# A change to a kernel

A Trainium2 kernel in raw Bass. Each change is traced through the code before it is run; then its result is given, and at the end why.

## The inputs

The reference program's inputs, by name, type and shape:

~~~text
x: float32 [64, 32, 256]
ctx_1024: float32 [64, 257, 256]
L0_xattn_Wk: float32 [256, 256]
L0_xattn_Wv: float32 [256, 256]
L0_xattn_bv: float32 [256]
L0_xattn_Wq: float32 [256, 256]
L0_xattn_bq: float32 [256]
L0_xattn_Wo: float32 [256, 256]
L0_xattn_bo: float32 [256]
L0_attn_w_qkv: float32 [256, 3072]
L0_attn_w_gate: float32 [256, 1024]
L0_attn_w_out: float32 [1024, 256]
L0_ffn_gate_w: float32 [8, 256]
L0_ffn_w1: float32 [8, 1024, 256]
L0_ffn_w2: float32 [8, 256, 1024]
L0_ffn_w3: float32 [8, 1024, 256]
~~~

## The kernel

This version passes the check below. Parts that the changes do not touch are left out, as marked.

~~~python
from contextlib import ExitStack
import numpy as np
import concourse.bass as bass
from concourse import mybir
F32 = mybir.dt.float32
F32R = mybir.dt.float32r
F16 = mybir.dt.float16
I32 = mybir.dt.int32
U32 = mybir.dt.uint32
ALU = mybir.AluOpType
ACT = mybir.ActivationFunctionType
AX = mybir.AxisListType
P = 128
B, T, D = 64, 32, 256
S = 257
DC = D // P
BT = P // T
NT = B // BT
KC = S // P
H, HD = 16, 64
HF = H * HD
FC = HF // P
# ... lines 23 to 64 left out
def wait(eng, sem, value):
    if isinstance(value, int) and value <= 0:
        return
    eng.wait_ge(sem, value)
# ... lines 69 to 81 left out
def build(nc, ctx, a, out):
# ... lines 83 to 112 left out
    w_out_hi = nc.alloc_sbuf_tensor_at("w_out_hi", [P, FC, D], F32R, offset=at["low"])
    w_out = place("w_out", [P, FC, D])
# ... lines 115 to 147 left out
    qkT = place("qkT", [P, 2, DC, P])
    mx = place("mx", [P, 2, 1])
    nmx = place("nmx", [P, 2, 1])
    rs = place("rs", [P, 2, 1])
    rrs = place("rrs", [P, 2, 1])
    prob = place("prob", [P, 2, S + 3])
    p_last = place("p_last", [P, 2, BT])
    pT = place("pT", [P, 2, KC, P])
    pTl = place("pTl", [BT, 2, P])
    cn = place("cn", [P, D])
    cT = place("cT", [P, DC, P])
    zero = place("zero", [P, D])
    assert at["low"] <= W13_AT and at["late"] <= TOP_ADDR - 2 * DC * 4 * HF * 4, (at, W13_AT)
    at["low"], at["late"] = shared, LATE_AT
    neg = place("neg", [P, 2, 512], where="late")
    ex = place("ex", [P, 2, 512], where="late")
    att = place("att", [P, 2, FC, 2, T], where="late")
    den = place("den", [P, 2, FC * 2 * T], where="late")
    w_out_lo = place("w_out_lo", [P, FC, D], F32R, "late")
    goh = place("goh", [P, FC, 2 * P], F32R, "late")
    assert at["late"] <= TOP_ADDR - 2 * DC * 4 * HF * 4
    SPLIT_AT = W13_AT + EXP_BYTES
    att_hi = nc.alloc_sbuf_tensor_at("att_hi", [P, 2, FC, 2, T], F32R, offset=SPLIT_AT)
    att_lo = nc.alloc_sbuf_tensor_at("att_lo", [P, 2, FC, 2, T], F32R, offset=SPLIT_AT + 4 * 2 * FC * 2 * T)
    twos_r = nc.alloc_sbuf_tensor_at("twos_r", [P, P], F32R, offset=SPLIT_AT + 8 * 2 * FC * 2 * T)
    in_slot = nc.alloc_sbuf_tensor_at("in_slot", [P, NT * TOP, P], F16, offset=at["low"])
    qT = place("qT", [P, FC, 2 * P])
    kT = place("kT", [P, FC, 2 * P])
    in_tile = nc.alloc_sbuf_tensor_at("in_tile", [P, NT * TOP, TW], F32, offset=at["low"])
    cmp2_at = at["low"] + 4 * NT * TOP * TW
    v_sb = place("v_sb", [P, 2, HF])
    what_id = nc.alloc_sbuf_tensor_at("what_id", [P, NT * TOP, TW], F16, offset=at["low"])
    what_w = nc.alloc_sbuf_tensor_at("what_w", [P, NT * TOP, 2, TW], F16, offset=at["low"] + 4 * NT * TOP * TW)
    gol_at = at["low"]
    gol = nc.alloc_sbuf_tensor_at("gol", [P, 2, FC, 2 * P], F32R, offset=at["low"])
    goT = place("goT", [P, 2, FC, 2 * P])
    xT3 = nc.alloc_sbuf_tensor_at("xT3", [P, 2, DC, 2 * P], F32, offset=at["low"])
    apart = nc.alloc_sbuf_tensor_at("apart", [P, 2, 4, P], F32, offset=at["low"])
    xT_hi = place("xT_hi", [P, DC, 2 * P], F32R)
    xT_lo = place("xT_lo", [P, DC, 2 * P], F32R)
    scan = [nc.alloc_sbuf_tensor_at(f"scan{i}", [P, NT + 8, E], F32, offset=at["low"] + i * 4 * (NT + 8) * E) for i in range(2)]
    xn2 = place("xn2", [P, 2, D])
    XN_T = NT - 2 * 2
    xn3_first = nc.alloc_sbuf_tensor_at("xn3_first", [P, XN_T, D], F32, offset=W13_AT)
    xn3_last = nc.alloc_sbuf_tensor_at("xn3_last", [P, NT - XN_T, D], F32, offset=gol_at)
    def xn3(t):
        return xn3_first[:, t, :] if t < XN_T else xn3_last[:, t - XN_T, :]
    def xn3_round(r):
        return xn3_first[:, 2 * r:2 * r + 2, :] if 2 * r < XN_T else xn3_last[:, 2 * r - XN_T:2 * r - XN_T + 2, :]
# ... lines 197 to 203 stand in the diff
    ACT_Q = 4
    mean3 = place("mean3", [P, 2])
    dif3 = place("dif3", [P, 2])
    sum3 = place("sum3", [P, 2])
    sq3 = place("sq3", [P, 2])
    rstd3 = place("rstd3", [P, 2])
    sc_at = at["low"]
    sc = place("sc", [P, NT, E])
    m8 = place("m8", [P, NT, 8])
    i8 = place("i8", [P, NT, 8], U32)
    pick_at = at["low"]
    pick = place("pick", [P, NT * TOP])
    chosen = place("chosen", [P, NT * TOP, E])
    both = place("both", [P, NT, E])
    tiles = [place(f"tiles{i}", [P, 4 + E]) for i in range(2)]
    rank = place("rank", [P, NT * TOP])
    lead = place("lead", [P, NT * TOP])
    inf = place("inf", [P, NT * TOP])
    tilef = place("tilef", [P, NT * TOP])
    dv = place("dv", [P, NT])
    spare = place("spare", [P, SLOT_TILES])
    assert at["low"] <= W13_AT, (at, W13_AT)
    at["low"] = cmp2_at
    e1 = place("e1", [P, NT])
    e1p = place("e1p", [P, NT])
    top_w = place("top_w", [P, NT, TOP])
    w_h = place("w_h", [P, NT * TOP], F16)
    w_d = place("w_d", [P, NT * TOP])
    w_l = place("w_l", [P, NT * TOP], F16)
    cmp = place("cmp", [P, E, MAXT])
    cmp2 = nc.alloc_sbuf_tensor_at("cmp2", [P, SLOT_TILES, E], F32, offset=sc_at)
    assert sc_at + 4 * SLOT_TILES * E <= pick_at
    prod = place("prod", [P, NT * TOP, E])
    pos = place("pos", [P, NT * TOP], I32)
    pos_tile = place("pos_tile", [P, NT * TOP], I32)
    pos_in = place("pos_in", [P, NT * TOP], I32)
    tef = place("tef", [P, SLOT_TILES])
    assert at["low"] <= cmp2_at + 4 * (2 * HF - NT * TOP * TW)
    at["low"] = experts_at
    w_hi = place("w_hi", [P, 6, PC], F32R)
    w_lo = place("w_lo", [P, 6, PC], F32R)
    xh = place("xh", [P, DC, P], F32R)
    xl = place("xl", [P, DC, P], F32R)
    h_sb = place("h_sb", [P, HID])
    hh = place("hh", [P, HC, P], F32R)
    hl = place("hl", [P, HC, P], F32R)
    w2_sb = place("w2_sb", [P, HC, D])
    y_sb = place("y_sb", [P, D])
    xs_sb = place("xs_sb", [P, D])
    assert at["low"] <= W13_AT, (at, W13_AT)
    ps = ctx.enter_context(nc.psum_tensor("ps", [P, 8, 512], F32))
# ... lines 255 to 273 left out
    (a_ln, a_tr, a_hi, a_lo, a_qk, a_neg, a_e, a_qku, a_gt, a_gtu, a_v, a_vu, a_sc, a_att, a_den, a_de, a_rec, a_norm,
     a_num, a_o, a_y, a_x2, a_bn) = (sem("a_" + n) for n in (
         "ln", "tr", "hi", "lo", "qk", "neg", "e", "qk_used", "gate", "gate_used", "v", "v_used", "sc", "att", "den",
         "de", "rec", "norm", "num", "o", "y", "x2", "bn"))
    a_gh, a_gl, a_wh, a_wl, a_wr = (sem("a_" + n) for n in ("gate_hi", "gate_lo", "w_out_hi", "w_out_lo", "w_out_round"))
    (g_part, g_var, g_sq, g_rs, g_ln, g_tr, g_xT, g_mm, g_sc, g_max, g_idx, g_keep) = (sem("g_" + n) for n in (
        "part", "var", "sq", "rs", "ln", "tr", "xT", "mm", "sc", "max", "idx", "keep"))
    r_step, r_d, r_e1, r_both, r_rank, r_id, r_what, r_in, r_rows, r_tab, r_map, r_done, r_w = (
        sem("r_" + n) for n in ("step", "d", "e1", "both", "rank", "id", "what", "in", "rows", "tab", "map", "done", "w"))
# ... lines 283 to 363 left out
    def _(pool):
# ... lines 365 to 377 left out
        for t in range(NT):
            pool.wait_ge(x_ln, t + 1)
            pool.tensor_tensor(x_all[:, t, :], x_all[:, t, :], bias[:, :], ALU.add).then_inc(x_bias, 1)
# ... lines 381 to 386 left out
        for n in range(4):
            pair = lambda t: t[:, 2 * n:2 * n + 2, :].rearrange("p c d -> p (c d)")
            pool.tensor_copy(pair(goh), pair(w_out)).then_inc(a_wh, 1)
            pool.wait_ge(a_wh, n + 1)
            pool.tensor_tensor(pair(w_out_lo), pair(w_out), pair(goh).bitcast(F32), ALU.subtract).then_inc(a_wl, 1)
            pool.wait_ge(a_wl, n + 1)
            pool.tensor_copy(pair(w_out_hi), pair(goh).bitcast(F32)).then_inc(a_wr, 1)
        NR = NT // 2
        def keep_x(r):
            rows = slice(2 * r * P, (2 * r + 2) * P)
            pool.wait_ge(a_x2, r + 1)
            pool.dma_start(out[rows, :].rearrange("(t p) d -> p t d", p=P), x_all[:, 2 * r:2 * r + 2, :]).then_inc(o_init, 16)
        def keep_xn(r):
            rows = slice(2 * r * P, (2 * r + 2) * P)
            pool.wait_ge(g_ln, 2 * r + 2)
            pool.dma_start(xn_d[rows, :].rearrange("(t p) d -> p t d", p=P), xn3_round(r)).then_inc(
# ... lines 403 to 412 left out
        for r in range(NR - 1):
            att_split(r)
            if r < NR - 2:
# ... lines 416 to 418 left out
        for r in range(NR - 2, NR):
            keep_xn(r - 1)
            keep_x(r)
        keep_xn(NR - 1)
# ... lines 423 to 432 left out
        def scatter(t):
# ... lines 434 to 437 left out
            pool.indirect_dma_start(out, bass.IndirectOffsetOnAxis(slot_row[:, t:t + 1], 0), y_sb[:, :], None,
                                    compute_op=ALU.add).then_inc(f_st, 16)
# ... lines 440 to 445 left out
    def _(pe):
        def mm3(dst, l_hi, l_lo, r_hi, r_lo, first, last):
            pe.matmul(dst, l_hi, r_hi, start=first, stop=False)
            pe.matmul(dst, l_hi, r_lo, start=False, stop=False)
            return pe.matmul(dst, l_lo, r_hi, start=False, stop=last)
# ... lines 451 to 553 left out
        NR = NT // 2
        def a_trs(r):
            if not valid(r, NR):
                return
            wait(pe, a_ln, 2 * r + 2)
            wait(pe, a_o, 8 * r - 8)
# ... lines 560 to 564 left out
        def across(bank, f):
            for half in range(2):
                cols = slice(f + half * P, f + (half + 1) * P)
                for dc in range(DC):
                    m = mm3(ps[:, bank, half * 2 * P:(half + 1) * 2 * P], wa_hi[:, dc, cols], wa_lo[:, dc, cols],
                            xT_hi[:, dc, :], xT_lo[:, dc, :], dc == 0, dc == DC - 1)
            return m
        def a_qks(r, ns):
            for n in ns:
                if n < 4:
                    wait(pe, a_vu, 4 * (r - 1) + n + 1)
                else:
                    wait(pe, a_qku, 8 * r + n - 3)
                across(n % 4, (n % 2) * HF + (n // 2) * 2 * P).then_inc(a_qk, 1)
        def a_gates(r, ns=range(4)):
            for n in ns:
                wait(pe, a_qku, 8 * r + n + 5)
                if r == NR - 1 and n == 3:
                    wait(pe, a_vu, 4 * r + 4)
                across(n, 3 * HF + n * 2 * P).then_inc(a_gt, 1)
        def a_values(r, s, js=range(2)):
            for j in js:
                n = 2 * s + j
                wait(pe, a_qku if r == NR - 1 and n == 3 else a_gtu, 8 * r + 8 if r == NR - 1 and n == 3 else 4 * r + n + 1)
                f = 2 * HF + j * 512
                for dc in range(DC):
                    m = mm3(ps[:, n, :], xT_hi[:, dc, s * P:(s + 1) * P], xT_lo[:, dc, s * P:(s + 1) * P],
                            wa_hi[:, dc, f:f + 512], wa_lo[:, dc, f:f + 512], dc == 0, dc == DC - 1)
                m.then_inc(a_v, 1)
        def a_scores(r, s):
            wait(pe, a_qku, 8 * r + 8)
            wait(pe, a_o, 8 * r)
            for c in range(FC):
                for b in range(BT):
                    tok = slice(s * P + b * T, s * P + (b + 1) * T)
                    for h in range(2):
                        rows = slice(h * HD, (h + 1) * HD)
                        m = pe.matmul(ps[b * T:(b + 1) * T, 4 + h, (s * FC + c) * T:(s * FC + c + 1) * T],
                                      kT[rows, c, tok], qT[rows, c, tok], start=True, stop=True,
                                      tile_position=(h * HD, b * T))
            if s == 1:
                m.then_inc(a_sc, 1)
        def a_dens_split(r):
            pe.wait_ge(a_two, 1)
            wait(pe, a_sl, 2 * r + 2)
            for s in range(2):
                rows = lambda t: t[:, s, :, :, :].rearrange("p c h t -> p (c h t)")
                pe.matmul(ps[:, 4 + s, :], twos_r[:, :], rows(att_hi), start=True, stop=False)
                pe.matmul(ps[:, 4 + s, :], twos_r[:, :], rows(att_lo), start=False, stop=True).then_inc(a_den, 1)
        def a_dens(r):
            wait(pe, a_att, 2 * r + 2)
            for s in range(2):
                pe.matmul(ps[:, 4 + s, :], con[:, C_TWOS:C_TWOS + P], att[:, s, :, :, :].rearrange("p c h t -> p (c h t)"),
# ... lines 618 to 624 stand in the diff
                for h in range(2):
                    for b in range(BT):
                        rows = slice(b * T, (b + 1) * T)
                        m = pe.matmul(ps[h * HD:(h + 1) * HD, 4 + b, (s * FC + c) * T:(s * FC + c + 1) * T],
                                      v_sb[rows, s, (2 * c + h) * HD:(2 * c + h + 1) * HD], att[rows, s, c, h, :],
# ... lines 630 to 641 stand in the diff
        def astep(r, u):
            before = valid(r - 1, NR)
            if before:
                wait(pe, a_lo, r + 1)
                a_qks(r, range(0, 4))
                a_dens_split(r - 1)
            a_qks(r, range(4 if before else 6, 8))
            if r == 0:
                pe.wait_ge(s_split_lo, NPIECE)
            a_gates(r, range(4) if r < NR - 1 else range(3))
            if r == NR - 1:
                a_nums(r - 1, 0)
                a_values(r, 0)
# ... lines 655 to 663 stand in the diff
                    a_nums(r - 1, s)
                a_values(r, s)
                if not before and s == 0:
                    a_scores(r, 0)
            a_trs(r + 1)
            if not before:
                a_scores(r, 1)
                return
            for s in range(2):
                a_proj(r - 1, 1 - u, s)
                a_scores(r, s)
        def g_trs(r):
            wait(pe, g_ln, 2 * r + 2)
            wait(pe, a_gtu, 2 * NT)
            wait(pe, g_xT, r - 1)
            for dc in range(DC):
                for s in range(2):
                    m = pe.transpose(ps[:, r % 2, dc * 2 * P + s * P:dc * 2 * P + (s + 1) * P],
                                     xn3(2 * r + s)[:, dc * P:(dc + 1) * P], ident)
# ... lines 683 to 688 stand in the diff
                for dc in range(DC):
                    m = pe.matmul(ps[:, bank, t * E:(t + 1) * E], xT3[:, r % 2, dc, s * P:(s + 1) * P], gw[:, dc, :],
                                  start=dc == 0, stop=dc == DC - 1)
            m.then_inc(g_mm, 1)
        def warm(n):
            for _ in range(n):
                pe.matmul(ps[:, 5, 0:256], ident, con[:, 0:256], start=True, stop=True)
        def ranks():
            pe.wait_ge(r_both, 1)
            pe.matmul(ps[:, 0, 0:NT * E], con[:, C_LOW:C_LOW + P], both[:, :, :].rearrange("p t e -> p (t e)"), start=True, stop=False)
# ... lines 699 to 725 stand in the diff
            warm(6)
            ranks()
            warm(20)
        a_trs(0)
        xstep(NT - 1, 1)
        pe.wait_ge(s_split_lo, NQK)
        wait(pe, a_lo, 1)
        a_qks(0, range(0, 2))
        xstep(NT, 0)
        a_qks(0, range(2, 4))
        xstep(NT + 1, 1)
        a_qks(0, range(4, 6))
        for r in range(NR):
            astep(r, r % 2)
        drain(NR - 1, (NR - 1) % 2)
        for q in (0, 1, 2, 4, 5, 6, 3, 7):
            if q < ACT_Q:
                pe.wait_ge(r_ain, q + 1)
            else:
                pe.wait_ge(r_in, q - ACT_Q + 1)
            pe.wait_ge(r_id, q // 4 + 1)
            for n in range(4 * q, 4 * q + 4):
                m = pe.matmul(ps[:, 6, 0:TW], in_slot[:, n, :], what_id[:, n, :], start=n == 0, stop=n == TOP * NT - 1)
        m.then_inc(r_rows, 1)
        warm(5)
        for q in range(TOP * NT // 4):
            if q % 4 == 0:
                pe.wait_ge(r_what, 2 * (q // 4 + 1))
            for n in range(4 * q, 4 * q + 4):
                m = pe.matmul(ps[:, 7, 0:2 * TW], in_slot[:, n, :], what_w[:, n, :, :].rearrange("p k t -> p (k t)"),
                              start=n == 0, stop=n == TOP * NT - 1)
        m.then_inc(r_tab, 1)
        def xtr(t):
            if not valid(t, SLOT_TILES):
                return
            wait(pe, f_xs, 16 * (t + 1))
            wait(pe, f_xl, t)
            for dc in range(DC):
                m = pe.transpose(ps[:, 6, dc * P:(dc + 1) * P], xs_sb[:, dc * P:(dc + 1) * P], ident)
            m.then_inc(f_xtr, 1)
        def up(t):
            if not valid(t, SLOT_TILES):
                return
            wait(pe, f_xl, t + 1)
            for c in range(4):
                wait(pe, f_silu if c % 2 == 0 else f_h, 2 * t - 1 + c // 2)
                wait(pe, f_ulo, 4 * t + c + 1)
                for dc in range(DC):
                    cols = slice(dc * 512, (dc + 1) * 512)
                    m = mm3(ps[:, c, :], xh[:, dc, :], xl[:, dc, :], w_hi[:, c, cols], w_lo[:, c, cols],
                            dc == 0, dc == DC - 1)
                m.then_inc(f_up, 1)
        def down(t):
# ... lines 779 to 782 left out
            for c in range(HC):
# ... lines 784 to 787 left out
                m = mm3(ps[:, 7, 0:D], hh[:, c, :], hl[:, c, :], w_hi[:, 4 + half_, cols], w_lo[:, 4 + half_, cols],
# ... lines 789 to 813 left out
    def _(act):
# ... lines 815 to 872 left out
        NR = NT // 2
        def a_hi_ev(r):
            if not valid(r, NR):
# ... lines 876 to 880 left out
            for n in ns:
                wait(act, a_qk, 8 * r + n + 1)
                wait(act, a_e, 8 * r + n - 1)
                act.activation(neg[:, n % 2, :], ps[:, n % 4, :], ACT.Relu, scale=-1.0).then_inc(a_neg, 1)
                wait(act, a_neg, 8 * r + n + 1)
                wait(act, a_qku, 8 * r + n - 1)
                act.activation(ex[:, n % 2, :], neg[:, n % 2, :], ACT.Exp, scale=-1.0).then_inc(a_e, 1)
        def pair(t, n):
            return t[:, 2 * n:2 * n + 2, :].rearrange("p c n -> p (c n)")
        def gated_hi(r, u, s):
            wait(act, a_o, 8 * r + 4 * s + 4)
            wait(act, a_y, r)
            rows = slice(s * P, (s + 1) * P)
            for k in range(2):
                cs = slice(4 * k, 4 * k + 4)
                act.activation(goh[:, cs, rows], goT[:, u, cs, rows], ACT.Copy).then_inc(a_gh, 1)
        def den_ev(r):
            for s in range(2):
                wait(act, a_den, 2 * r + s + 1)
                act.activation(den[:, s, :], ps[:, 4 + s, :], ACT.Identity, bias=con[:, C_EPS2:C_EPS2 + 1]).then_inc(a_de, 1)
        def gates(r, u, ns=range(4)):
            for n in ns:
                wait(act, a_gt, 4 * r + n + 1)
                wait(act, a_y, r - 1)
                act.activation(goT[:, u, 2 * n:2 * n + 2, :].rearrange("p c n -> p (c n)"), ps[:, n, :], ACT.Tanh,
                               scale=0.5).then_inc(a_gtu, 1)
        def values(r, s):
            for j in range(2):
                wait(act, a_v, 4 * r + 2 * s + j + 1)
                wait(act, a_num, 2 * (r - 1) + s + 1)
                act.activation(v_sb[:, s, j * 512:(j + 1) * 512], ps[:, 2 * s + j, :], ACT.Copy).then_inc(a_vu, 1)
        def g_sqrt(r):
            if not valid(r, NR):
                return
            wait(act, g_var, r + 1)
            act.activation(rstd3[:, :], rstd3[:, :], ACT.Sqrt, bias=eps[:, 0:1]).then_inc(g_sq, 1)
        def g_xT_ev(r):
            wait(act, g_tr, r + 1)
            wait(act, g_mm, r - 1)
            act.activation(xT3[:, r % 2, :, :], ps[:, r % 2, :].rearrange("p (c d) -> p c d", c=DC), ACT.Copy).then_inc(g_xT, 1)
        def astep(r, u):
            before = valid(r - 1, NR)
            if before:
                elu_parts(r, range(0, 4))
                den_ev(r - 1)
            elu_parts(r, range(4 if before else 6, 8))
            gates(r, u, range(4) if r < NR - 1 else range(3))
            for s in range(2):
                if before:
# ... lines 930 to 935 stand in the diff
                deviation(1, SECOND_LN[1], len(FIRST_LN) + 1)
            g_sqrt(r - 2)
# ... lines 938 to 950 stand in the diff
            g_xT_ev(6)
            g_xT_ev(7)
        def in_slots(qs):
            for k, q in enumerate(qs):
                wait(act, r_ain, k - 1)
                for j in range(4):
                    m = act.activation(apart[:, k % 2, j, :], con[:, C_I128:C_I128 + P], ACT.Abs, scale=-1.0,
                                       bias=inf[:, 4 * q + j:4 * q + j + 1])
                m.then_inc(r_apart, 1)
                act.wait_ge(r_apart, k + 1)
                act.activation(in_slot[:, 4 * q:4 * q + 4, :].rearrange("p n s -> p (n s)"),
                               apart[:, k % 2, :, :].rearrange("p n s -> p (n s)"), ACT.Relu, scale=-1.0, bias=ones[:, 0:1]).then_inc(r_ain, 1)
        a_hi_ev(0)
        xstep(NT - 1, 1)
        elu_parts(0, range(0, 2))
        xstep(NT, 0)
        elu_parts(0, range(2, 6))
        for r in range(NR):
            astep(r, r % 2)
        drain(NR - 1, (NR - 1) % 2)
        act.wait_ge(r_d, 1)
        act.activation(e1[:, :], dv[:, :], ACT.Exp).then_inc(r_e1, 1)
        act.wait_ge(r_inf, 1)
        in_slots(range(ACT_Q))
        def up_hi(t, cs, e):
            if not valid(t, SLOT_TILES):
                return
            for c in cs:
                wait(act, f_up, 4 * (t - 1) + c + 1)
                act.activation(w_hi[:, c, :].rearrange("p (c n) -> p c n", c=DC),
                               w13[:, bass.ds(e, 1), c % 2, :, c // 2 * 512:(c // 2 + 1) * 512].rearrange("p a c n -> p (a c) n"),
                               ACT.Copy).then_inc(f_uhi, 1)
        def down_hi(t):
            if not valid(t, SLOT_TILES):
                return
            for c in range(2):
                wait(act, f_w2[c], 16 * (t + 1))
                wait(act, f_dn, 2 * (t - 1) + c + 1)
                src = w2_sb[:, c * HC // 2:(c + 1) * HC // 2, :].rearrange("p c d -> p (c d)")
                act.activation(w_hi[:, 4 + c, :], src, ACT.Copy).then_inc(f_dhi, 1)
        def silu(t, j):
            if not valid(t, SLOT_TILES):
                return
            wait(act, f_up, 4 * t + 2 * j + 1)
            wait(act, f_t, t)
            act.activation(h_sb[:, j * 512:(j + 1) * 512], ps[:, 2 * j, :], ACT.Silu).then_inc(f_silu, 1)
        def x_hi(t):
            if not valid(t, SLOT_TILES):
                return
# ... lines 1000 to 1038 left out
    def _(dve):
# ... lines 1040 to 1044 left out
        def variance(n, ts, done):
# ... lines 1046 to 1050 left out
            dve.tensor_tensor(mean_, even(1), odd(1), ALU.add).then_inc(s_part, 1)
            dve.tensor_tensor(half_, even(1), odd(1), ALU.subtract).then_inc(s_part, 1)
            dve.tensor_tensor(rstd_, even(2), odd(2), ALU.add).then_inc(s_part, 1)
# ... lines 1054 to 1060 left out
            dve.tensor_tensor(rstd_, rstd_, sq_, ALU.add).then_inc(s_var, 1)
# ... lines 1062 to 1080 left out
        NR = NT // 2
        def a_lns(r):
            if not valid(r, NR):
# ... lines 1084 to 1113 left out
        def x1(t, p):
# ... lines 1115 to 1118 left out
            dve.tensor_tensor(row(t), ps[:, 7, 0:D], row(t), ALU.add).then_inc(x_x1, 1)
# ... lines 1120 to 1126 left out
                variance(1, SECOND_LN[0], x_bn)
            x1(t - 2, p)
            if t == 1:
                inverse(0, FIRST_LN[1], 1)
            if valid(t - 2, NT):
                wait(dve, x_x1, t - 1)
            ln(t + 3, 1 - p)
            if isinstance(t, int) and t == -2:
                quarter(1)
            if isinstance(t, int) and t == -1:
                quarter(2)
                quarter(3)
            if valid(t - 2, NT):
                stats_of(t - 2, 1, x_bn)
        for t in range(-3, NT - 1):
            if t == NT - 2:
                inverse(1, SECOND_LN[0], len(FIRST_LN))
                dve.wait_ge(l_z, 32)
                a_lns(0)
            xstep(t, t % 2)
        def a_lo_ev(r):
            if not valid(r, NR):
                return
            wait(dve, a_hi, r + 1)
            dve.tensor_tensor(xT_lo[:, :, :], ps[:, 7 if r else 2, :].rearrange("p (c d) -> p c d", c=DC), xT_hi[:, :, :].bitcast(F32),
                              ALU.subtract).then_inc(a_lo, 1)
        def masks(r):
            mask = con[:, C_MASK:C_MASK + T].rearrange("p (a b t) -> p a b t", a=1, b=1).to_broadcast([P, 2, FC, T])
            wait(dve, a_sc, r + 1)
            for h in range(2):
                dve.tensor_tensor(att[:, :, :, h, :], ps[:, 4 + h, :].rearrange("p (s c t) -> p s c t", s=2, c=FC), mask,
                                  ALU.mult).then_inc(a_att, 1)
        def elu(r, n):
            if not valid(r, NR):
                return
            wait(dve, a_e, 8 * r + n + 1)
            wait(dve, a_sc, r)
            dst = kT if n % 2 else qT
            dve.scalar_tensor_tensor(dst[:, n // 2 * 2:n // 2 * 2 + 2, :].rearrange("p c n -> p (c n)"), ps[:, n % 4, :], 0.0,
                                     ex[:, n % 2, :], ALU.max, ALU.add).then_inc(a_qku, 1)
        def recip(r, k):
            if not valid(r, NR):
                return
            s, half_ = k // 2, slice(k % 2 * 256, (k % 2 + 1) * 256)
            wait(dve, a_de, 2 * r + s + 1)
            dve.reciprocal(den[:, s, half_], den[:, s, half_]).then_inc(a_rec, 1)
        def norm_att(r, s):
            wait(dve, a_rec, 4 * r + 2 * s + 2)
            a = att[:, s, :, :, :].rearrange("p c h t -> p (c h t)")
# ... lines 1176 to 1181 stand in the diff
                dve.scalar_tensor_tensor(g, g, 1.0, num, ALU.add, ALU.mult).then_inc(a_o, 1)
        def pair(t, n):
            return t[:, 2 * n:2 * n + 2, :].rearrange("p c n -> p (c n)")
        def gated_lo(r, u, s):
            rows = slice(s * P, (s + 1) * P)
            for k in range(2):
                cs = slice(4 * k, 4 * k + 4)
                wait(dve, a_gh, 4 * r + 2 * s + k + 1)
                dve.tensor_tensor(gol[:, u, cs, rows], goT[:, u, cs, rows], goh[:, cs, rows].bitcast(F32),
                                  ALU.subtract).then_inc(a_gl, 1)
# ... lines 1192 to 1198 stand in the diff
            rows = bn6[2][:, 2 * r:2 * r + 2, :]
            wait(dve, a_x2, r + 1)
            for s in range(2):
                stats_of(2 * r + s, 2, a_bn)
            wait(dve, a_bn, 2 * r + 2)
            wait(dve, g_ln, 2 * r)
            dve.tensor_tensor(mean3[:, :], rows[:, :, 1], rows[:, :, 4], ALU.add).then_inc(g_part, 1)
            dve.tensor_tensor(dif3[:, :], rows[:, :, 1], rows[:, :, 4], ALU.subtract).then_inc(g_part, 1)
            dve.tensor_tensor(sum3[:, :], rows[:, :, 2], rows[:, :, 5], ALU.add).then_inc(g_part, 1)
            wait(dve, g_part, 5 * r + 3)
            dve.scalar_tensor_tensor(sq3[:, :], dif3[:, :], 0.25, dif3[:, :], ALU.mult, ALU.mult).then_inc(g_part, 1)
            wait(dve, g_part, 5 * r + 4)
            dve.scalar_tensor_tensor(rstd3[:, :], sum3[:, :], 1.0 / D, sq3[:, :], ALU.mult, ALU.add).then_inc(g_var, 1)
            dve.tensor_scalar(mean3[:, :], mean3[:, :], 0.5, None, ALU.mult).then_inc(g_part, 1)
        def g_lns(r):
            if not valid(r, NR):
                return
            wait(dve, g_sq, r + 1)
            dve.reciprocal(rstd3[:, :], rstd3[:, :]).then_inc(g_rs, 1)
            wait(dve, g_part, 5 * r + 5)
            wait(dve, g_rs, r + 1)
            for s in range(2):
                dve.tensor_scalar(xn3(2 * r + s), x_all[:, 2 * r + s, :], mean3[:, s:s + 1], rstd3[:, s:s + 1],
                                  ALU.subtract, ALU.mult).then_inc(g_ln, 1)
        def astep(r, u):
            before = valid(r - 1, NR)
            if before:
                masks(r - 1)
            if before:
                for n in range(3):
                    elu(r, n)
                recip(r - 1, 0)
                elu(r, 3)
                elu(r, 4)
                recip(r - 1, 1)
                elu(r, 5)
                norm_att(r - 1, 0)
            elu(r, 6)
            if before:
                recip(r - 1, 2)
            elu(r, 7)
            if before:
                recip(r - 1, 3)
                norm_att(r - 1, 1)
            a_lns(r + 1)
            if before:
                for s in range(2):
                    gated(r - 1, 1 - u, s)
                    gated_lo(r - 1, 1 - u, s)
# ... lines 1248 to 1252 left out
            if r == NR - 1:
                return
            g_lns(r - 2)
            if before:
                x2(r - 1)
# ... lines 1258 to 1262 left out
        def top_two(part):
            ts = slice(*PARTS[part])
            n = ts.stop - ts.start
            ns = slice(ts.start * TOP, ts.stop * TOP)
            wait(dve, g_mm, ts.stop // 2)
            dve.tensor_copy(sc[:, ts, :].rearrange("p t e -> p (t e)"), ps[:, LOGIT_BANK[part], ts.start * E:ts.stop * E]).then_inc(g_sc, 1)
            wait(dve, g_sc, part + 1)
            for t in range(ts.start, ts.stop):
                dve.max(m8[:, t, :], sc[:, t, :]).then_inc(g_max, 1)
            wait(dve, g_max, ts.stop)
            for t in range(ts.start, ts.stop):
                dve.max_index(i8[:, t, :], m8[:, t, :], sc[:, t, :]).then_inc(g_idx, 1)
            wait(dve, g_idx, ts.stop)
            link(dve.tensor_copy(pick[:, ns].rearrange("p (t k) -> p t k", k=TOP), i8[:, ts, 0:TOP]))
            link(dve.tensor_tensor(chosen[:, ns, :], pick[:, ns].rearrange("p (n a) -> p n a", a=1).to_broadcast([P, n * TOP, E]),
                                   con[:, C_IOTA:C_IOTA + E].rearrange("p (a e) -> p a e", a=1).to_broadcast([P, n * TOP, E]),
                                   ALU.is_equal))
            by_k = chosen[:, ns, :].rearrange("p (t k) e -> p t k e", k=TOP)
            link(dve.tensor_tensor(both[:, ts, :], by_k[:, :, 0, :], by_k[:, :, 1, :], ALU.add))
        def places():
            dve.wait_ge(r_rank, 1)
            seen = ps[:, 0, 0:NT * E].rearrange("p (t e) -> p t e", e=E)
            by_k = lambda b: b[:, :, :].rearrange("p (t k) e -> p t k e", k=TOP)
            for k in range(TOP):
                link(dve.tensor_tensor(by_k(prod)[:, :, k, :], by_k(chosen)[:, :, k, :], seen, ALU.mult))
            link(dve.reduce_sum(rank[:, :], prod[:, :, :], AX.X))
            link(dve.tensor_copy(pos[:, :], rank[:, :]))
            dve.tensor_scalar(pos_in[:, :], pos[:, :], P - 1, None, ALU.bitwise_and).then_inc(r_step, 1)
            dve.tensor_scalar(pos_tile[:, :], pos[:, :], P.bit_length() - 1, None, ALU.logical_shift_right).then_inc(r_step, 1)
            steps[0] += 2
            dve.wait_ge(r_step, steps[0])
            dve.tensor_copy(inf[:, :], pos_in[:, :]).then_inc(r_inf, 1)
            link(dve.tensor_copy(lead[:, :], pos_tile[:, :]))
            dve.wait_ge(r_inf, 1)
        def in_slots(qs):
            for q in qs:
                dve.tensor_tensor(in_slot[:, 4 * q:4 * q + 4, :],
                                  con[:, C_I128:C_I128 + P].rearrange("p (a s) -> p a s", a=1).to_broadcast([P, 4, P]),
                                  inf[:, 4 * q:4 * q + 4].rearrange("p (n a) -> p n a", a=1).to_broadcast([P, 4, P]),
                                  ALU.is_equal).then_inc(r_in, 1)
        def counts():
            for b in scan:
                link(dve.memset(b[:, 0:8, :], 0.0))
            link(dve.tensor_copy(scan[0][:, 8:8 + LATE_T, :], both[:, 0:LATE_T, :]))
            cur = 0
            for d in (1, 2, 4, 8):
                link(dve.tensor_tensor(scan[1 - cur][:, 8:8 + LATE_T, :], scan[cur][:, 8:8 + LATE_T, :],
                                       scan[cur][:, 8 - d:8 - d + LATE_T, :], ALU.add))
                cur = 1 - cur
            assert cur == 0
            for b in tiles:
# ... lines 1314 to 1336 stand in the diff
        a_lo_ev(0)
        xstep(NT - 1, 1)
        elu(0, 0)
        elu(0, 1)
        xstep(NT, 0)
        elu(0, 2)
        elu(0, 3)
        xstep(NT + 1, 1)
        elu(0, 4)
        elu(0, 5)
        dve.wait_ge(s_split_lo, NPIECE)
        for r in range(NR):
            astep(r, r % 2)
        drain(NR - 1, (NR - 1) % 2)
        def up_lo(t, cs, e):
            if not valid(t, SLOT_TILES):
                return
            for c in cs:
                wait(dve, f_uhi, 4 * t + c + 1)
                dve.tensor_tensor(w_lo[:, c, :].rearrange("p (c n) -> p c n", c=DC),
                                  w13[:, bass.ds(e, 1), c % 2, :, c // 2 * 512:(c // 2 + 1) * 512].rearrange("p a c n -> p (a c) n"),
                                  w_hi[:, c, :].bitcast(F32).rearrange("p (c n) -> p c n", c=DC), ALU.subtract).then_inc(f_ulo, 1)
        def expert(t):
            return dve.value_load(tile_e[0:1, bass.ds(t, 1)], min_val=0, max_val=E - 1) if valid(t, SLOT_TILES) else None
        top_two(2)
        for t in range(LATE_T, NT - 1):
            link(dve.tensor_tensor(scan[0][:, 8 + t, :], scan[0][:, 7 + t, :], both[:, t, :], ALU.add))
        dve.tensor_tensor(scan[0][:, 7 + NT, :], scan[0][:, 6 + NT, :], both[:, NT - 1, :], ALU.add).then_inc(r_both, 1)
        dve.tensor_tensor(dv[:, :], m8[:, :, 1], m8[:, :, 0], ALU.subtract).then_inc(r_d, 1)
        places()
        link(dve.tensor_tensor(cmp[:, :, :], ps[:, 1, 0:E].rearrange("p (e a) -> p e a", a=1).to_broadcast([P, E, MAXT]),
                               con[:, C_STEP:C_STEP + MAXT].rearrange("p (a m) -> p a m", a=1).to_broadcast([P, E, MAXT]),
                               ALU.is_gt))
        link(dve.reduce_sum(tiles[0][:, 4:], cmp[:, :, :], AX.X))
        cur = 0
        for d in (1, 2, 4):
            link(dve.tensor_tensor(tiles[1 - cur][:, 4:], tiles[cur][:, 4:], tiles[cur][:, 4 - d:4 - d + E], ALU.add))
            cur = 1 - cur
        end = tiles[cur]
        link(dve.tensor_tensor(prod[:, :, :], chosen[:, :, :],
                               end[:, 3:3 + E].rearrange("p (a e) -> p a e", a=1).to_broadcast([P, TOP * NT, E]), ALU.mult))
        link(dve.reduce_sum(rank[:, :], prod[:, :, :], AX.X))
        link(dve.tensor_tensor(tilef[:, :], rank[:, :], lead[:, :], ALU.add))
        def over_tiles(v, n):
            return v.rearrange("p (n a) -> p n a", a=1).to_broadcast([P, n, TW])
        dve.wait_ge(g_keep2, 16 * (NT - XN_T) // 2)
        for h in range(2):
            n = TOP * NT // 2
            ns = slice(h * n, (h + 1) * n)
# ... lines 1386 to 1400 left out
        dve.scalar_tensor_tensor(slot_row[:, :], ps[:, 6, 0:SLOT_TILES], -1.0, spare[:, :], ALU.add, ALU.add).then_inc(r_done, 1)
        dve.wait_ge(r_e1, 1)
        link(dve.tensor_scalar(e1p[:, :], e1[:, :], 1.0, None, ALU.add))
# ... lines 1404 to 1413 left out
        dve.scalar_tensor_tensor(slot_w[:, :], ps[:, 7, TW:TW + SLOT_TILES], 1.0 / LOW_SCALE, slot_w[:, :],
                                 ALU.mult, ALU.add).then_inc(r_w, 1)
# ... lines 1416 to 1495 left out
~~~

## The check

Each version is built for the chip and then run in the instruction-level simulator with its race detector on. The run must end, and the outputs must be finite and agree with the reference within bounds. A version can fail by a data race, a semaphore race, a deadlock, NaN or inf, wrong values, a read of memory that it has not written, or a refusal by the build. The simulator fills memory that was never written with NaN and refuses most reads of bytes that still belong to an earlier tile. The race detector takes semaphore waits and drains, with what follows from them, as order. Queue order serves between TensorE's matmuls and transposes, except in the row-tile case below; on another engine it does not order a compute instruction's write after an earlier compute instruction's read, whatever the distance. It also counts as data races, when nothing orders them, two engines on one PSUM bank and 32-partition quadrant, reads included; two matmuls from different row tiles of one tiling mode into one bank and quadrant; and two Pool instructions in which different Q7 cores both read or both write the same 16 partitions, the cores being counted from each operand's start partition. A wait on an engine's compute instruction covers its earlier compute instructions. Most reads of SBUF or PSUM bytes last written under another tensor's name are refused, padding included.

## Change 1, to the kernel above

~~~diff
--- before.py
+++ after.py
@@ -197,7 +197,9 @@
     PC = 1024
     LOW_SCALE = 2048.0
     PARTS = ((0, 6), (6, NT - 4), (NT - 4, NT))
-    LOGIT_BANK = (2, 3, 4)
+    LOGIT_BANK = (3, 6, 4)
+    def out_bank(r):
+        return 2 if r >= NT // 2 - 2 else 6
     LATE_T = NT - 4
     def part_of(t):
         return sum(t >= hi for lo, hi in PARTS)
@@ -618,7 +620,9 @@
                           start=True, stop=True).then_inc(a_den, 1)
         def a_nums(r, s):
             wait(pe, a_norm, 2 * r + s + 1)
-            wait(pe, a_x2, r)
+            wait(pe, a_x2, r if r < NR - 1 else r - 1)
+            if r == NR - 1:
+                wait(pe, a_de, 2 * r + 2)
             wait(pe, a_vu, 4 * r + 4)
             wait(pe, a_o, 8 * r + 4 * s)
             for c in range(FC):
@@ -630,12 +634,17 @@
                                       start=True, stop=True, tile_position=(b * T, h * HD))
             m.then_inc(a_num, 1)
         def a_proj(r, u, s, cs=range(FC)):
-            wait(pe, a_o, 8 * r + 8)
+            if r < NR - 1:
+                wait(pe, a_o, 8 * r + 8)
+            if r == NR - 2:
+                wait(pe, a_vu, 4 * (NR - 1) + 3)
+            if r == NR - 1:
+                wait(pe, a_x2, r)
             wait(pe, a_gl, 4 * r + 2 * s + 2)
             wait(pe, a_wr, 4)
             rows = slice(s * P, (s + 1) * P)
             for c in cs:
-                m = mm3(ps[:, 6, s * D:(s + 1) * D], goh[:, c, rows], gol[:, u, c, rows], w_out_hi[:, c, :], w_out_lo[:, c, :],
+                m = mm3(ps[:, out_bank(r), s * D:(s + 1) * D], goh[:, c, rows], gol[:, u, c, rows], w_out_hi[:, c, :], w_out_lo[:, c, :],
                         c == 0, c == FC - 1)
             if s == 1 and c == FC - 1:
                 m.then_inc(a_y, 1)
@@ -655,9 +664,10 @@
                 a_nums(r - 1, 1)
                 a_values(r, 1, range(1))
                 a_scores(r, 0)
+                a_scores(r, 1)
                 a_values(r, 1, range(1, 2))
+                a_dens(r)
                 a_gates(r, range(3, 4))
-                a_scores(r, 1)
                 return
             for s in range(2):
                 if before:
@@ -683,6 +693,8 @@
             m.then_inc(g_tr, 1)
         def g_logits(r):
             wait(pe, g_xT, r + 1)
+            if part_of(2 * r):
+                wait(pe, a_o, 8 * NR)
             bank = LOGIT_BANK[part_of(2 * r)]
             for s in range(2):
                 t = 2 * r + s
@@ -699,27 +711,25 @@
             pe.matmul(ps[:, 0, 0:NT * E], ones, scan[0][:, 7:7 + NT, :].rearrange("p t e -> p (t e)"), start=False, stop=True)
             pe.matmul(ps[:, 1, 0:E], ones, scan[0][:, 7 + NT, :], start=True, stop=True).then_inc(r_rank, 1)
         def drain(r, u):
-            a_proj(r - 1, 1 - u, 0, range(0, FC // 2))
-            a_dens(r)
-            a_proj(r - 1, 1 - u, 0, range(FC // 2, FC))
+            a_proj(r - 1, 1 - u, 0)
+            a_nums(r, 0)
             a_proj(r - 1, 1 - u, 1)
+            a_nums(r, 1)
             g_trs(0)
             g_trs(1)
+            a_proj(r, u, 0)
             g_logits(0)
-            a_nums(r, 0)
+            a_proj(r, u, 1)
             g_trs(2)
             g_logits(1)
-            a_nums(r, 1)
             g_trs(3)
             g_logits(2)
-            a_proj(r, u, 0)
-            a_proj(r, u, 1)
+            g_trs(4)
             g_logits(3)
-            g_trs(4)
             g_trs(5)
             g_logits(4)
+            g_logits(5)
             g_trs(6)
-            g_logits(5)
             g_logits(6)
             g_trs(7)
             g_logits(7)
@@ -930,6 +940,7 @@
                     gated_hi(r - 1, 1 - u, s)
                 values(r, s)
             if r == NR - 1:
+                den_ev(r)
                 gates(r, u, range(3, 4))
             a_hi_ev(r + 1)
             if r == 0:
@@ -938,13 +949,13 @@
             if r < NR - 1:
                 act.activation(one_e[:, :], eps[:, 0:1], ACT.Exp)
         def drain(r, u):
-            den_ev(r)
-            for k in range(3):
-                g_xT_ev(k)
+            g_xT_ev(0)
             gated_hi(r, u, 0)
+            g_xT_ev(1)
             gated_hi(r, u, 1)
+            g_xT_ev(2)
+            g_sqrt(r - 1)
             g_xT_ev(3)
-            g_sqrt(r - 1)
             g_xT_ev(4)
             g_xT_ev(5)
             g_sqrt(r)
@@ -1176,6 +1187,8 @@
             dve.tensor_tensor(a, a, den[:, s, :], ALU.mult).then_inc(a_norm, 1)
         def gated(r, u, s):
             wait(dve, a_num, 2 * r + s + 1)
+            if r == NR - 1:
+                wait(dve, a_gtu, 4 * NR)
             for b in range(BT):
                 g = goT[:, u, :, s * P + b * T:s * P + (b + 1) * T]
                 num = ps[:, 4 + b, s * FC * T:(s + 1) * FC * T].rearrange("p (c t) -> p c t", t=T)
@@ -1192,7 +1205,7 @@
         def x2(r):
             rows = x_all[:, bass.ds(2 * r, 2), :].rearrange("p a d -> p (a d)")
             wait(dve, a_y, r + 1)
-            dve.tensor_tensor(rows, ps[:, 6, :], rows, ALU.add).then_inc(a_x2, 1)
+            dve.tensor_tensor(rows, ps[:, out_bank(r), :], rows, ALU.add).then_inc(a_x2, 1)
         def g_stats(r):
             if not valid(r, NR):
                 return
@@ -1314,23 +1327,23 @@
                 link(dve.memset(b[:, 0:4], 0.0))
         def drain(r, u):
             masks(r)
-            g_lns(r - 2)
             recip(r, 0)
             recip(r, 1)
-            x2(r - 1)
             norm_att(r, 0)
             recip(r, 2)
             recip(r, 3)
             norm_att(r, 1)
             gated(r, u, 0)
+            x2(r - 1)
             gated_lo(r, u, 0)
             gated(r, u, 1)
+            g_lns(r - 2)
             gated_lo(r, u, 1)
             g_stats(r - 1)
-            top_two(0)
             g_lns(r - 1)
             x2(r)
             g_stats(r)
+            top_two(0)
             g_lns(r)
             top_two(1)
             counts()
~~~

### Trace

**Step 1. The diff, hunk by hunk.** NT=16, NR=8, FC=8, T=32.
- Constants: `LOGIT_BANK` (2,3,4)→(3,6,4); `out_bank(r)` is 2 for r=6,7, else 6.
- PE `a_nums(7)`: `a_x2` wait 7→6, new `a_de` wait 16.
- PE `a_proj`: no `a_o` wait at r=7; `a_vu`≥31 at r=6; `a_x2`≥7 at r=7; output in `out_bank(r)`.
- PE `astep(7)`: `a_scores(7,1)` earlier; `a_dens(7)` before gate 3.
- PE `g_logits`: `a_o`≥64 for parts 1 and 2.
- PE `drain`: reordered.
- ACT: `den_ev(7)` moves before gate 3; drain reordered.
- DVE: `gated(7)` waits `a_gtu`≥32; `x2` reads `out_bank(r)`; drain reordered.

**Step 2. Bank 2 for `a_proj(6)`.** Bank 2 was last filled by `a_values(7,1)` with n=2 and read by ACT `values`. The `a_vu` counts for r=7 are 29, 30, 31, 32 for n=0..3, so 31 is exactly the bank-2 read. Gate 2 was read earlier on ACT, and PE took `a_gtu`≥31 before writing values n=2. The elu reads ended at `a_qku` 64, which gate 3 waits for. Bank 2 is free.

**Step 3. The s halves in bank 2.** `a_proj(6,0)` runs all eight c, then `a_proj(6,1)` starts in columns 256 up. Its start clears the has_written bits of the whole bank, not data, as the Trainium skill's PSUM page states. Group s=0 is already finished, so its sums survive. `a_y`=7 follows and `x2(6)` waits for it. `a_proj(7,0)` waits `a_x2`≥7, so DVE has left bank 2 before the next start.

**Step 4. Does `a_nums(7)` still have its banks?** It writes banks 4..7. Bank 6 was last a projection at r=5; `x2(5)` gives `a_x2`=6, so the lowered value 6 is right. Banks 4 and 5 were read by `den_ev(7)`, giving `a_de` 15 and 16; the new wait of 16 covers both. `gated(6)` is covered by `a_o`≥56. Bank 7's `a_lo_ev(7)` read is covered by `a_lo`≥8 in `astep(7)`. For s=1, `a_o`≥60 means `gated(7,0)` has left all four banks.

**Step 5. `a_scores(7,0)`, `a_scores(7,1)` back to back.** Both need `a_qku` 64 and `a_o` 56. Row tile h*64 always goes to bank 4+h, so no two row tiles share a bank. In `a_nums`, row tile 32b has its own bank 4+b.

**Step 6. `a_dens(7)` inside `astep(7)`.** It waits `a_att`≥16, from `masks(7)`, first in the DVE drain. Could this be a cycle? `masks(7)` needs `a_sc`=8, given by `a_scores(7,1)`, issued before. To reach it DVE must pass `gated_lo(6,1)`, which needs ACT `gated_hi(6,1)`; that stands before `values(7,1)` and needs only `a_o` 56 and `a_y` 6. There is no ring. ACT then runs `values(7,1)`, `den_ev(7)` and gate 3; PE issues values n=3, dens, then gate 3 after `a_vu`≥32. The order is the same on both sides. Lines 1248 to 1252 of DVE's astep are left out and unchanged.

**Step 7. Old data under `a_dens(7)` and `den`.** `a_att` 16 says that DVE has read banks 4 and 5 and, before that, finished `norm_att(6)`, the last reader of `den`. ACT writes `den` after `a_den` 15/16, hence after that. `norm_att(7,s)` overwrites `att` after `a_rec`, whose recips wait `a_de`, itself after the dens matmul of that s.

**Step 8. `goT` and gate 3.** With `den_ev(7)` ahead of gate 3, `a_de` no longer covers the Tanh write of chunks 6 and 7. `gated(7)` reads all chunks; `wait(dve, a_gtu, 4 * NR)` is 32, exactly gate 3. Gate 3 depends on PE's `a_gates`, which needs only `a_qku` 64 and `a_vu` 32, so the wait is satisfiable.

**Step 9. Drain, first part, by hand.**
- PE: proj(6,0), nums(7,0) with `a_num`=15, proj(6,1) with `a_y`=7, nums(7,1) waiting `a_norm` 16 and `a_o` 60, then trs(0), trs(1).
- DVE: both `norm_att(7)`, `gated(7,0)` makes `a_o`=60, `x2(6)` makes `a_x2`=7, `gated_lo(7,0)` needs `a_gh` 30.
- ACT: `g_xT_ev(0)` needs `g_tr` 1, then `gated_hi(7,0)`.

Does `a_gh` hang on something behind DVE? trs(0) sits behind nums(7,1), whose `a_o` 60 DVE raised before `gated_lo`. It does not. Then `gated(7,1)` uses `a_num` 16 and raises 64. `g_lns(5)` needs `g_sq` 6 from ACT's astep(7). `gated_lo(7,1)` needs `gated_hi(7,1)`, behind `g_xT_ev(1)`, which needs trs(1), already issued.

**Step 10. Removed `a_o` wait in `a_proj(7)`.** It reads `goh` and `gol[:,1]` rows s after `a_gl` 30 or 32, and ACT's `goh` write precedes through `a_gh`. While PE reads s=0, ACT and DVE write the s=1 columns: disjoint bytes. The overwrite of `goh` waits `a_y`≥7. Bank 2 is not one that `gated` reads, so the wait served only the old bank 6.

**Step 11. Logit banks.** Part 0 (r=0..2) writes bank 3. ACT's reads of values n=3 and gate 3 are covered by `a_gtu`≥32 in `g_trs`. Part 1 (r=3..5) writes bank 6 and part 2 bank 4; both are read by `gated(7)` until `a_o`=64, which the new wait requires. `top_two(0)` reads bank 3 at `g_mm` 3, when PE has moved to bank 6; `top_two(1)` reads bank 6 at `g_mm` 6, when PE writes bank 4. Later uses of these banks follow `r_both`, which DVE raises after all three reads.

**Step 12. Drain, second part.** PE: proj(7,0), logits 0, proj(7,1), trs 2, logits 1, trs 3, logits 2, trs 4, logits 3, trs 5, logits 4, logits 5, trs 6, logits 6, trs 7, logits 7.
- `g_xT_ev(2)` needs `g_tr` 3 and `g_mm` 1: both available.
- `g_sqrt(6)` needs `g_var` 7 from `g_stats(6)`, after `a_x2` 7 and `gated_lo(7,1)`; neither needs `g_xT_ev(2)`.
- logits 5 needs `g_xT` 6; `g_xT_ev(5)` needs `g_tr` 6 and `g_mm` 4, both issued before.
- `g_sqrt(7)` needs `g_stats(7)`, after `x2(7)` and `a_y` 8: proj(7,1).
- `top_two(0)` needs logits 2, hence `g_xT_ev(2)`; ACT is not stuck before that.
- trs 7 needs `g_ln` 16 after `top_two(0)`: satisfiable.

**Step 13. Aliased SBUF.** `xT3` covers `xT_hi` and `xT_lo`; `g_xT_ev(0)` follows trs(0), and PE matmuls complete in order, so gate 3 has finished reading. `xn3_last` lies on `gol[:,0]`, last read by `a_proj(6)`; `g_lns(6)` follows `x2(6)`, which waited `a_y` 7. `rstd3` and `mean3` are rewritten only after `g_ln` 12 and 14; the relative order of stats and lns is unchanged.

**Step 14. Weighing.** No fault was found. The riskiest new accesses are gate 3's `goT` against `gated(7)`, closed by `wait(dve, a_gtu, 4 * NR)`, and logits in bank 6, closed by `wait(pe, a_o, 8 * NR)`. The queues of PE, ACT and DVE can be followed to the end without a ring. A pass is forecast; the doubt left lies in unprinted lines.

Verdict before the run: it passes the check (chance of passing: 88 in 100).

### Result

The version passed the check. It also gave the right result on a Trainium2 chip.

## Why change 1 passed

A near version failed with a data race:

~~~text
RaceCondition: Single-core race (core 0)
READ(goT_121) without proper synchronization with prior op WRITE(goT_121) which is Activation instruction #376, but this READ is only synchronized with Activation instructions through #375.
Prior Instruction I-7363 : ACT Activation wait:S[a_y]>=6 out=[dt.float32@goT_121_set+3584:[[4096, 128], [1, 512]]] in=[dt.float32@ps_set+1536:[[4096, 128], [1, 512]], 0, 0.5, 0] func=ActivationFunctionType.Tanh  update:S[a_gate_used]++1
[cut]
~~~

From that version to this one:

~~~diff
--- before.py
+++ after.py
@@ -1188,4 +1188,6 @@
         def gated(r, u, s):
             wait(dve, a_num, 2 * r + s + 1)
+            if r == NR - 1:
+                wait(dve, a_gtu, 4 * NR)
             for b in range(BT):
                 g = goT[:, u, :, s * P + b * T:s * P + (b + 1) * T]
~~~

The move of `den_ev(r)` in front of `gates(r, u, range(3, 4))` is where this could most easily have broken. In the passing kernel ACT ran gate 3 first and `den_ev(7)` later, in its drain. A wait on an engine's compute instruction covers its earlier compute instructions, so the chain `a_de`, `recip`, `norm_att`, `a_num`, `gated` also covered the Tanh.

Now `a_de` is raised before gate 3, and that chain says nothing about goT chunks 6 and 7, which `gated(7)` reads. `wait(dve, a_gtu, 4 * NR)` asks for 32, the increment of gate 3 at r=7.

The near version lacks only this wait. Its message names the pair: a READ of `goT_121` against ACT #376, a Tanh that reads `ps_set+1536` (bank 3) and writes at `goT_121_set+3584`. That offset is 1*2048 + 6*256, so u=1 and chunks 6 and 7. The read was ordered only through #375, likely the last `den_ev(7)` activation, which now stands just ahead.

The rule comes from the check and the message: a cross-engine read needs a semaphore chain from its writer. The Trainium skill's overview likewise calls unsynchronised concurrent access to the same memory a real hazard. The wait closes no ring. Gate 3 on PE waits for `a_qku` 64 and `a_vu` 32 and stands behind `a_dens(7)`, which waits for `a_att` 16, and DVE raises that in `masks(7)`, ahead of `gated(7)`.

The trace in hindsight. The forecast was right. Step 8 decided it: it saw that `a_de` no longer covers the Tanh and named the line that does.

Step 4 is false in one place: "Bank 6 was last a projection at r=5". `a_nums(6)` writes banks 4 to 7 after that projection, so bank 6 last held its output, read by `gated(6)`; `a_o` at 56, quoted in the same step, covers that read.

Step 8 says too little where it has gate 3 on PE need "only `a_qku` 64 and `a_vu` 32". In PE's queue it also stands behind `a_dens(7)` and its `a_att` 16, which step 6 had traced; `masks(7)` comes before `gated(7)` on DVE, so the conclusion holds.

Step 6 touched the left-out lines 1248 to 1252 and assumed they add no blocking wait; the pass settles that doubt for the simulator, and the chip run gave the right result.

To carry over. When a signalled instruction moves ahead of another on the same engine, list the later instruction's results and reads that other engines' instructions had covered only through that signal, and check that each of these now waits, directly or through a chain of waits and drains, on the later instruction's own semaphore or on that of a compute instruction or a drain behind it.
